# A change to a kernel

A Trainium2 kernel in raw Bass. Each change is traced through the code before it is run; then its result is given, and at the end why.

## The inputs

From the reference program:

~~~python
kernel_name = 'mk_xattn_seq_d2_seqx_r8_a4de69'
~~~

The reference program's inputs, by name, type and shape:

~~~text
x: float32 [4, 256, 256]
ctx_1024: float32 [4, 512, 128]
mask_BxS2_bk0: bool [4, 512]
L0_xattn_W_mem: float32 [256, 128]
L0_xattn_W_gate: float32 [256, 512]
L0_xattn_b_gate: float32 [256]
L0_xattn_norm_w: float32 [256]
L1_xattn_ln_q_g: float32 [256]
L1_xattn_ln_q_b: float32 [256]
L1_xattn_Wq: float32 [256, 1024]
L1_xattn_Wkv: float32 [128, 2048]
L1_xattn_Wo: float32 [1024, 256]
L1_xattn_attn_gate: float32 [1]
L1_xattn_ln_ff_g: float32 [256]
L1_xattn_ln_ff_b: float32 [256]
L1_xattn_W1: float32 [256, 1024]
L1_xattn_W2: float32 [1024, 256]
L1_xattn_ff_gate: float32 [1]
~~~

## The kernel

This version passes the check below. Parts that the changes do not touch are left out, as marked.

~~~python
from contextlib import ExitStack
import concourse.bass as bass
from concourse import mybir
F32 = mybir.dt.float32
F32R = mybir.dt.float32r
BF16 = mybir.dt.bfloat16
U8 = mybir.dt.uint8
I32 = mybir.dt.int32
ALU = mybir.AluOpType
ACT = mybir.ActivationFunctionType
AX_X = mybir.AxisListType.X
P = 128
BANK = 512
HI, LO = 0, 1
MASKED = -(2.0 ** 100)
RMS_EPS = 1e-6
LN_EPS = 1e-5
WARM_UP = 9
def gated_attention_block(nc, x, ctx_in, mask, w_mem, w_gate, b_gate, norm_w, lnq_g, lnq_b, wq, wkv, wo,
                          attn_gate, lnf_g, lnf_b, w1, w2, ff_gate, out):
    B, N, D = x.shape
    M, E = ctx_in.shape[1:]
    INNER = wq.shape[1]
    FF = w1.shape[1]
    DH = 64
    H = INNER // DH
    T = N // P
    KT = M // P
    K = D // P
    PAIRS = H // 2
    FM = FF // P
    HOT = KT - 1
    assert (T, KT, K, DH * 2, D, E) == (2, 4, 2, P, 2 * P, P)
    def prologue():
        yield ("wmem",)
        yield ("xT", 0)
        yield ("ctxT", 0)
        yield ("y", 0)
        yield ("scores", "ctx", 0, 0)
        yield ("exp", "ctx", 0, 0)
        yield ("norm", "ctx", 0, 0)
        yield ("weights",)
        for b in range(1, B):
            yield ("ctxT", b)
        yield ("spread", "ctx", 0, 0)
        yield ("k", "hot", 0)
        yield ("k", "hot", 1)
        yield ("splitq", 0)
        yield ("u", 0)
        yield ("k", "hot", 2)
        yield ("k", "hot", 3)
        yield ("gate", 0)
        yield ("fuse", 0)
        yield ("rms", 0)
        yield ("k", "hot", 4)
        yield ("xT", 1)
        yield ("x1", 0)
        yield ("ln1", 0)
        yield ("k", "hot", 5)
        yield ("splitq", 1)
        yield ("mask",)
        yield ("xhat", 0)
        yield ("k", "hot", 6)
        yield ("y", 1)
        yield ("tiles",)
        yield ("k", "hot", 7)
        yield ("v", "hot", 0, 0)
        yield ("v", "hot", 0, 1)
        yield ("scores", "ctx", 1, 0)
        yield ("exp", "ctx", 1, 0)
        yield ("xhT", 0)
        yield ("norm", "ctx", 1, 0)
        yield ("flag",)
        yield ("v", "hot", 1, 0)
        yield ("v", "hot", 1, 1)
        yield ("q", 0, 0)
        yield ("splito", 0)
        yield ("splito", 1)
    def body(nt):
        units = 4 * nt
        def between(b, slot):
            more = b + 1 < B
            if slot == 0:
                before = [("spread", "ctx", b + 1, 0)] if more else [("h2T", 0, 0), ("x2hat", 1)]
                before.append(("q", b, 1))
                if nt == 1 and b == 0:
                    before += [("v", "hot", s, h) for s in (2, 3) for h in range(2)]
                after = [("u", b + 1)] if more else []
            elif slot == 1:
                before = [("gate", b + 1)] if more else [("q", b, 2), ("h2T", 0, 1)]
                after = [("fuse", b + 1), ("q", b, 2), ("rms", b + 1)] if more else []
            elif slot == 2:
                before = [("x1", b + 1), ("ln1", b + 1), ("q", b, 3)] if more else [("q", b, 3)]
                after = [("xhat", b + 1)] if more else [("x2hat", 2)]
                if b + 2 < B:
                    before.append(("xT", b + 2))
                elif more:
                    after.append(("split1", 0))
            else:
                before = [("xhT", b + 1)] if more else []
                after = [("q", b + 1, 0)] if more else []
                if b + 2 < B:
                    before = [("y", b + 2)] + before
                    after = [("scores", "ctx", b + 2, 0), ("exp", "ctx", b + 2, 0), ("norm", "ctx", b + 2, 0)] + after
                elif more:
                    before.append(("x2hat", 0))
                    after.append(("split1", 1))
                else:
                    after.append(("split2", 0))
            return before, after
        held = None
        owed = None
        def use():
            yield ("av", *held)
        for b in range(B):
            if nt > 1:
                if held:
                    yield ("spread", "head", *held)
                    if owed:
                        yield ("wo", *owed)
                    yield from use()
                    owed, held = (held[0], held[1] // nt), None
                for pair in range(PAIRS):
# ... lines 124 to 174 left out
    with ExitStack() as stack:
        def sb(name, shape, dt=F32):
            return stack.enter_context(nc.sbuf_tensor(name, shape, dt))
        def sem(name):
            return stack.enter_context(nc.semaphore(name))
        def psum(name, shape):
            return stack.enter_context(nc.psum_tensor(name, shape, F32))
        ident = sb("ident", [P, P])
# ... lines 183 to 187 left out
        tile_any = sb("tile_any", [B * KT, 1])
# ... lines 189 to 193 left out
        ctxT = sb("ctxT", [P, B, M])
# ... lines 195 to 224 left out
        RING = 4
# ... lines 226 to 245 left out
        h2T_pair = nc.alloc_sbuf_tensor_at("h2T_pair", [P, 2, K, 2 * N], F32R, offset=l0_start)
        w1_parts = [nc.alloc_sbuf_tensor_at(n, [P, 2048], F32R, offset=at)
                    for n, at in (("w1_hi", ctx_start), ("w1_lo", gate_start))]
        bank = [psum(f"bank{i}", [P, BANK]) for i in range(8)]
        GEN, PROJ, SC, SPREAD, CONTEXT = bank[0:2], bank[2], bank[3:5], bank[5:7], bank[7]
# ... lines 251 to 258 left out
        const_ready = sem("const_ready")
        flag_ready = sem("flag_ready")
        warm_ready = sem("warm_ready")
        flag_step = sem("flag_step")
        pool_step = sem("pool_step")
        gates_ready = sem("gates_ready")
        out_done = sem("out_done")
        pe = {k: sem(f"pe_{k}") for k in ("xT", "ctxT", "gatew", "gatem", "mask", "y", "scores", "spread",
                                          "u", "gate", "xhT", "k", "v", "q", "av", "wo", "h2T", "ff1", "ff2")}
        act = {k: sem(f"act_{k}") for k in ("xT", "y", "exp", "spread", "u", "tanh", "square", "xhT", "k", "v", "o",
                                            "h2T", "gelu", "geluhi", "wsplit", "gatew", "wmem", "bgate", "mask")}
        dve = {k: sem(f"dve_{k}") for k in ("xT", "u", "ctxT", "gatew", "wmem", "bgate", "negmax", "rcp", "spread",
                                            "gated", "ms", "ve", "xhat", "xhT", "k", "v", "q", "o", "wo",
                                            "ve2", "x2hat", "h2T", "gelu", "out", "wsplit", "mask")}
        pool = {k: sem(f"pool_{k}") for k in ("rms", "rstd", "probs", "rstd2", "wsplit", "scaled", "affine")}
        PRO = list(prologue())
        plans = {nt: PRO + list(body(nt)) for nt in (1, KT)}
        def counts(nt):
            seen, place = {}, {}
            for st in plans[nt]:
                seen[st[0]] = seen.get(st[0], 0) + 1
                place[st] = seen[st[0]]
            return place
        class Path:
            def __init__(self, nt):
                self.nt = nt
                self.plan = plans[nt]
                self.at = counts(nt)
                self.units = 4 * nt
                self.heads = 4 // nt
                self.general = []
                for st in self.plan:
                    n = {"xT": 1, "ctxT": 1, "weights": 4, "y": 1, "u": 1, "gate": 2, "xhT": 1, "k": 1,
                         "v": 1, "q": 1, "h2T": 1, "ff1": 1, "ff2": 1}.get(st[0], 0)
                    self.general += [(st, i) for i in range(n)]
                self.use = {key: n for n, key in enumerate(self.general)}
                self.all_scores = T * sum(st[0] == "scores" for st in self.plan)
                assert self.all_scores % RING == 0
            def bank(self, st, i=0):
                return GEN[self.use[(st, i)] % len(GEN)]
            def bank_free(self, st, i=0):
                n = self.use[(st, i)] - len(GEN)
                if n < 0:
                    return []
                old, j = self.general[n]
                c = self.at[old]
                return {
                    "xT": [(dve["xT"], c)], "ctxT": [(dve["ctxT"], c)], "weights": [(dve["gatew"], j + 1)],
                    "y": [(act["y"], c)], "u": [(dve["u"], c)], "gate": [(dve["gated"], T * (c - 1) + j + 1)],
                    "xhT": [(dve["xhT"], c)], "k": [(dve["k"], c), (act["k"], c)],
                    "v": [(act["v"], (c + 1) // 2)] if c % 2 else [(dve["v"], c // 2)],
                    "q": [(dve["q"], c)], "h2T": [(dve["h2T"], c)],
                    "ff1": [(act["gelu"], c)], "ff2": [(dve["out"], c)],
                }[old[0]]
            def score_no(self, kind, b, u, t):
                return T * (self.at[("scores", kind, b, u)] - 1) + t
            @staticmethod
            def split_no(st):
                return 2 * ("splitq", "splito", "split1", "split2").index(st[0]) + st[1] + 1
            def last_unit(self, pair):
                return (2 * pair + 1) // self.heads
            def quads(self, b, u):
                return 4 * b + (u + 1) // self.nt
            def keys_of(self, b):
                return "hot" if self.nt == 1 else b
        paths = {nt: Path(nt) for nt in (1, KT)}
        def cols_of(st):
            return slice(st[1] * 1024, (st[1] + 1) * 1024)
        def split_matmul(bank_ap, lhs, rhs, start, stop):
            for n, (a, c) in enumerate(((HI, HI), (HI, LO), (LO, HI))):
                last = nc.tensor.matmul(bank_ap, lhs(a), rhs(c), start=start and n == 0, stop=stop and n == 2)
            return last
        def spread_to(eng, path, st, t):
            kind, b, u = st[1:]
            if kind == "ctx":
                if b:
                    eng.wait_ge(pe["u"], b)
                return ctx_probsT[:, :, t * P:(t + 1) * P]
            unit = b * path.units + u
            if unit >= 2:
                eng.wait_ge(pe["av"], unit - 1)
            return probsT[:, unit % 2, :, t * P:(t + 1) * P]
        def x2hat_buf(b):
            return xhat if b % 2 else fused
        def mem_view(part):
            return gate_mem_pair[:, part, D:2 * D].rearrange("e (p k) -> e k p", k=K)
        def mem_bank(bank_ap):
            return bank_ap[:, 0:D].rearrange("e (k p) -> e k p", k=K)
        block = stack.enter_context(nc.Block())
        @block.sync
        def _(sp):
            def load(dst, src, s):
                sp.dma_start(dst, src).then_inc(s, 16)
            def load_x(b):
                load(x_sb[:, b * T:(b + 1) * T, :], x[b].rearrange("(t p) d -> p t d", p=P), x_in[b])
            def load_ctx(b):
                load(ctx_sb[:, b * KT:(b + 1) * KT, :], ctx_in[b].rearrange("(t p) e -> p t e", p=P), ctx_in_sem[b])
# ... lines 356 to 389 left out
        def _(gp):
            nc.gpsimd.memset(ident[:, :], 0.0).then_inc(pool_step, 1)
            nc.gpsimd.memset(ones_row[:, :], 1.0).then_inc(const_ready, 1)
            nc.gpsimd.memset(ones_bf[:, :], 1.0).then_inc(const_ready, 1)
# ... lines 394 to 399 left out
            nc.gpsimd.memset(k_split[DH:P, :, :, 0, :], 0.0).then_inc(const_ready, 1)
            def run(path, plan):
                for st in plan:
                    c = path.at[st]
# ... lines 404 to 448 left out
            run(paths[1], PRO)
            gp.wait_ge(flag_ready, 1)
            short = gp.value_load(short_flag[0:1, 0:1], min_val=0, max_val=1)
            with gp.If(short == 1):
# ... lines 453 to 456 left out
        def _(sc):
            sc.dma_start(ctx_sb[:, 0:KT, :], ctx_in[0].rearrange("(t p) e -> p t e", p=P)).then_inc(ctx_in_sem[0], 16)
            def run(path, plan):
                for st in plan:
                    kind, c = st[0], path.at[st]
                    if kind == "xT":
                        b = st[1]
                        sc.wait_ge(pe["xT"], c)
                        if b:
                            sc.wait_ge(pe["gate"], T * b)
                        nc.scalar.copy(xT_pair[:, HI, :, :], path.bank(st)[:, :].rearrange("p (k n) -> p k n", k=K)
                                       ).then_inc(act["xT"], 1)
                    elif kind == "mask":
                        sc.wait_ge(w_in["mask"], 32)
# ... lines 471 to 514 left out
                    elif kind == "u":
                        sc.wait_ge(pe["u"], c)
                        if c > 1:
                            sc.wait_ge(pe["gate"], T * (c - 1))
                        nc.scalar.copy(uT_pair[:, HI, :], path.bank(st)[:, 0:N]).then_inc(act["u"], 1)
                    elif kind == "gate":
                        for t in range(T):
                            sc.wait_ge(pe["gate"], T * (c - 1) + t + 1)
                            if c > 1:
                                sc.wait_ge(act["square"], c - 1)
# ... lines 525 to 532 left out
                    elif kind == "xhT":
                        sc.wait_ge(pe["xhT"], c)
                        if c > 1:
                            sc.wait_ge(pe["q"], path.at[("q", st[1] - 1, 3)])
                        nc.scalar.copy(xhT_pair[:, HI, :, :], path.bank(st)[:, :].rearrange("p (k n) -> p k n", k=K)
                                       ).then_inc(act["xhT"], 1)
                    elif kind == "k":
                        sc.wait_ge(pe["k"], c)
# ... lines 541 to 550 left out
                    elif kind == "av":
                        b, u = st[1:]
                        if (u + 1) % path.nt == 0:
# ... lines 554 to 557 left out
                            nc.scalar.copy(oT_pair[:, HI, (g - 1) % 2, :, :],
                                           CONTEXT[:, :].rearrange("p (j n) -> p j n", j=2)).then_inc(act["o"], 1)
                    elif kind == "splitq":
                        sc.wait_ge(w_in["wq"], 16)
# ... lines 562 to 570 left out
                    elif kind == "split2":
                        sc.wait_ge(w_in["w2"], 16)
                        sc.wait_ge(pe["q"], path.at[("q", B - 1, 3)])
                        nc.scalar.copy(wq_pair[:, HI, cols_of(st)], stage[:, cols_of(st)]).then_inc(act["wsplit"], 1)
                    elif kind == "h2T":
# ... lines 576 to 579 left out
                        else:
                            sc.wait_ge(pe["gate"], T * B)
                        nc.scalar.copy(h2T_pair[:, HI, :, half * N:(half + 1) * N],
                                       path.bank(st)[:, :].rearrange("p (k n) -> p k n", k=K)
# ... lines 584 to 601 left out
            run(paths[1], PRO)
            sc.wait_ge(flag_ready, 1)
            short = sc.value_load(short_flag[0:1, 0:1], min_val=0, max_val=1)
            with sc.If(short == 1):
# ... lines 606 to 609 left out
        def _(ve_):
            def chain(ins):
                flag_count[0] += 1
                ins.then_inc(flag_step, 1)
                ve_.wait_ge(flag_step, flag_count[0])
            flag_count = [0]
            def tile_stats(b):
                for t in range(T):
                    last = nc.vector.bn_stats(stats[:, t, :], x_sb[:, b * T + t, :])
                chain(last)
            def aggregate(dst, at):
                for t in range(T):
                    last = nc.vector.bn_aggr(dst[:, at + t, :], stats[:, t, :])
                chain(last)
            def run(path, plan):
                for st in plan:
                    kind, c = st[0], path.at[st]
                    if kind == "xT":
                        ve_.wait_ge(act["xT"], c)
                        nc.vector.tensor_tensor(xT_pair[:, LO, :, :],
                                                path.bank(st)[:, :].rearrange("p (k n) -> p k n", k=K),
                                                xT_pair[:, HI, :, :].bitcast(F32), ALU.subtract
                                                ).then_inc(dve["xT"], 1)
                    elif kind == "u":
                        ve_.wait_ge(act["u"], c)
                        nc.vector.tensor_tensor(uT_pair[:, LO, :], path.bank(st)[:, 0:N],
                                                uT_pair[:, HI, :].bitcast(F32), ALU.subtract).then_inc(dve["u"], 1)
                    elif kind == "ctxT":
                        ve_.wait_ge(pe["ctxT"], c)
                        nc.vector.tensor_copy(ctxT[:, st[1], :], path.bank(st)[:, :]).then_inc(dve["ctxT"], 1)
                    elif kind == "weights":
                        ve_.wait_ge(act["gatew"], 1)
                        nc.vector.tensor_tensor(gate_xT_pair[:, LO, :, :],
                                                path.bank(st, 0)[:, :].rearrange("p (k n) -> p k n", k=K),
                                                gate_xT_pair[:, HI, :, :].bitcast(F32), ALU.subtract
                                                ).then_inc(dve["gatew"], 1)
                        ve_.wait_ge(pe["gatew"], 2)
                        nc.vector.tensor_copy(gate_cT[:, :, :], path.bank(st, 1)[:, :].rearrange("p (k n) -> p k n", k=K)
                                              ).then_inc(dve["gatew"], 1)
                        ve_.wait_ge(act["gatew"], 2)
                        nc.vector.tensor_tensor(mem_view(LO), mem_bank(path.bank(st, 2)),
                                                mem_view(HI).bitcast(F32), ALU.subtract).then_inc(dve["gatew"], 1)
                        ve_.wait_ge(act["gatew"], 3)
                        nc.vector.tensor_tensor(gate_mem_pair[:, LO, 0:D], path.bank(st, 3)[:, 0:D],
                                                gate_mem_pair[:, HI, 0:D].bitcast(F32), ALU.subtract
                                                ).then_inc(dve["gatew"], 1)
                        ve_.wait_ge(act["bgate"], 2)
                        nc.vector.tensor_tensor(bgate_pair[:, LO, :], bgate_row, bgate_pair[:, HI, :].bitcast(F32),
                                                ALU.subtract).then_inc(dve["bgate"], 1)
                    elif kind == "mask":
                        ve_.wait_ge(w_in["mask"], 32)
                        nc.vector.reduce_max(tile_any[:, :], mask_tiles[:, :], AX_X).then_inc(dve["mask"], 1)
                    elif kind == "flag":
                        ve_.wait_ge(pe["mask"], 1)
                        any_v = PROJ[0:1, 0:B * KT].rearrange("a (b t) -> a b t", t=KT)
                        chain(nc.vector.reduce_max(flag_work[:, 0:B], any_v[:, :, 0:HOT], AX_X))
                        chain(nc.vector.tensor_scalar(flag_work[:, B:2 * B], flag_work[:, 0:B], -1.0, 1.0,
                                                      ALU.mult, ALU.add))
                        chain(nc.vector.tensor_tensor(flag_work[:, 2 * B:3 * B], flag_work[:, B:2 * B],
                                                      any_v[:, :, HOT], ALU.mult))
                        nc.vector.tensor_reduce(short_flag[:, :], flag_work[:, 2 * B:3 * B], AX_X, ALU.min
                                                ).then_inc(flag_ready, 1)
                    elif kind == "wmem":
                        ve_.wait_ge(act["wmem"], 1)
                        nc.vector.tensor_tensor(wmem_pair[:, LO, :, :], wmem_sb[:, :, :],
                                                wmem_pair[:, HI, :, :].bitcast(F32), ALU.subtract
                                                ).then_inc(dve["wmem"], 1)
                    elif kind == "scores":
                        for t in range(T):
                            n = path.score_no(*st[1:], t)
                            r, hb = n % RING, (path.heads if st[1] == "head" else 1)
                            ve_.wait_ge(pe["scores"], n + 1)
                            nc.vector.tensor_reduce(neg_max[:, r, 0:hb],
                                                    SC[n % 2][:, :].rearrange("p (h k) -> p h k", h=hb),
                                                    AX_X, ALU.max, negate=True).then_inc(dve["negmax"], 1)
                    elif kind == "norm":
                        for t in range(T):
                            n = path.score_no(*st[1:], t)
                            r, hb = n % RING, (path.heads if st[1] == "head" else 1)
                            ve_.wait_ge(act["exp"], n + 1)
                            nc.vector.reciprocal(row_rcp[:, r, 0:hb], row_sum[:, r, 0:hb]).then_inc(dve["rcp"], 1)
                    elif kind == "spread":
                        n = path.score_no(*st[1:], 1)
                        ve_.wait_ge(pe["spread"], n + 1)
                        nc.vector.tensor_copy(spread_to(ve_, path, st, 1),
                                              SPREAD[n % 2][:, :].rearrange("p (j n) -> p j n", j=4)
                                              ).then_inc(dve["spread"], 1)
                    elif kind == "gate":
                        for t in range(T):
                            ve_.wait_ge(act["tanh"], T * (c - 1) + t + 1)
# ... lines 700 to 725 left out
                    elif kind == "xhat":
                        b = st[1]
                        ve_.wait_ge(pool["rstd"], c)
                        if c > 1:
                            ve_.wait_ge(pe["xhT"], c - 1)
                        for t in range(T):
                            last = nc.vector.tensor_scalar(xhat[:, t, :], x_sb[:, b * T + t, :], mean_var[:, t, 0:1],
                                                           rstd[:, t:t + 1], ALU.subtract, ALU.mult)
                        last.then_inc(dve["xhat"], 1)
                    elif kind == "xhT":
                        ve_.wait_ge(act["xhT"], c)
                        nc.vector.tensor_tensor(xhT_pair[:, LO, :, :],
                                                path.bank(st)[:, :].rearrange("p (k n) -> p k n", k=K),
                                                xhT_pair[:, HI, :, :].bitcast(F32), ALU.subtract
                                                ).then_inc(dve["xhT"], 1)
                    elif kind == "k":
                        ve_.wait_ge(pe["k"], c)
# ... lines 743 to 775 left out
                    elif kind == "split1":
                        ve_.wait_ge(act["wsplit"], path.split_no(st))
                        ve_.wait_ge(pe["gate"], T * B)
                        nc.vector.tensor_tensor(w1_parts[LO][:, cols_of(st)], stage[:, cols_of(st)],
                                                w1_parts[HI][:, cols_of(st)].bitcast(F32), ALU.subtract
# ... lines 781 to 801 left out
                    elif kind == "x2hat":
                        b = st[1]
                        ve_.wait_ge(pool["rstd2"], path.at[("ln2", b)])
                        if c > 2:
                            ve_.wait_ge(pe["h2T"], c - 2)
                        elif c == 2:
                            ve_.wait_ge(pe["xhT"], B)
                        else:
                            ve_.wait_ge(act["square"], B)
# ... lines 811 to 837 left out
            before = flag_count[0]
            ve_.wait_ge(flag_ready, 1)
            short = ve_.value_load(short_flag[0:1, 0:1], min_val=0, max_val=1)
            with ve_.If(short == 1):
# ... lines 842 to 846 left out
        def _(te):
            def free(path, st, i=0):
                for s, v in path.bank_free(st, i):
                    te.wait_ge(s, v)
            def run(path, plan):
                for st in plan:
                    kind, c = st[0], path.at[st]
                    if kind == "xT":
                        b = st[1]
                        te.wait_ge(x_in[b], 16)
                        free(path, st)
                        for k in range(K):
                            for t in range(T):
                                last = nc.tensor.transpose(path.bank(st)[:, k * N + t * P:k * N + (t + 1) * P],
                                                           x_sb[:, b * T + t, k:D:K], ident[:, :])
                        last.then_inc(pe["xT"], 1)
                    elif kind == "ctxT":
                        b = st[1]
                        te.wait_ge(ctx_in_sem[b], 16)
                        free(path, st)
                        for j in range(KT):
                            last = nc.tensor.transpose(path.bank(st)[:, j * P:(j + 1) * P], ctx_sb[:, b * KT + j, :],
                                                       ident[:, :])
                        last.then_inc(pe["ctxT"], 1)
                    elif kind == "weights":
                        te.wait_ge(w_in["wgate"], 16)
                        for i in range(2):
                            free(path, st, i)
                            for k in range(K):
                                for dt in range(K):
                                    last = nc.tensor.transpose(
                                        path.bank(st, i)[:, k * D + dt * P:k * D + (dt + 1) * P],
                                        wgate_sb[:, dt, i * D + k:(i + 1) * D:K], ident[:, :])
                            last.then_inc(pe["gatew"], 1)
                        free(path, st, 2)
                        for k in range(K):
                            last = nc.tensor.transpose(path.bank(st, 2)[:, k * P:(k + 1) * P], wmem_sb[:, k, :],
                                                       ident[:, :])
                        last.then_inc(pe["gatew"], 1)
                        te.wait_ge(dve["gatew"], 2)
                        free(path, st, 3)
                        for k in range(K):
                            last = nc.tensor.matmul(path.bank(st, 3)[:, 0:D], wmem_sb[:, k, :], gate_cT[:, k, :],
                                                    start=k == 0, stop=k == K - 1)
                        last.then_inc(pe["gatem"], 1)
                    elif kind == "tiles":
                        te.wait_ge(dve["mask"], 1)
                        nc.tensor.matmul(PROJ[0:1, 0:B * KT], tile_any[:, :], ident[0:B * KT, 0:B * KT], start=True,
                                         stop=True).then_inc(pe["mask"], 1)
                    elif kind == "y":
                        if c == 1:
                            te.wait_ge(dve["wmem"], 1)
                        te.wait_ge(dve["xT"], c)
                        free(path, st)
                        for k in range(K):
                            last = split_matmul(path.bank(st)[:, 0:N], lambda a: wmem_pair[:, a, k, :],
                                                lambda a: xT_pair[:, a, k, :], k == 0, k == K - 1)
                        last.then_inc(pe["y"], 1)
                    elif kind == "scores":
                        what, b, u = st[1:]
                        for t in range(T):
                            n = path.score_no(what, b, u, t)
                            if n >= 2:
                                te.wait_ge(act["exp"], n - 1)
                            toks = slice(t * P, (t + 1) * P)
                            if what == "ctx":
                                if t == 0:
                                    te.wait_ge(act["y"], path.at[("y", b)])
                                    te.wait_ge(dve["ctxT"], path.at[("ctxT", b)])
                                last = nc.tensor.matmul(SC[n % 2][:, :], yT[:, toks], ctxT[:, b, :],
                                                        start=True, stop=True)
                            else:
                                if t == 0:
                                    te.wait_ge(dve["q"], path.at[("q", b, (u * path.heads) // 4)])
                                    if u == 0:
                                        keys = path.at[("k", path.keys_of(b), PAIRS - 1)]
                                        te.wait_ge(act["k"], keys)
                                        te.wait_ge(dve["k"], keys)
                                        te.wait_ge(const_ready, 6)
                                if path.nt == 1:
                                    kept = mask_bias[0:1, b * M + HOT * P:b * M + (HOT + 1) * P]
                                    bias = kept.rearrange("a (h k) -> a h k", h=1).to_broadcast([1, 4, P])
                                    nc.tensor.matmul(SC[n % 2][:, :].rearrange("p (h k) -> p h k", h=4),
                                                     ones_bf[0:1, :], bias, start=True, stop=False)
                                    for i in range(2):
                                        last = nc.tensor.matmul(
                                            SC[n % 2][:, i * 2 * P:(i + 1) * 2 * P], q_sb[:, 2 * u + i, toks],
                                            k_split[:, 2 * u + i, b, :, :], start=False, stop=i == 1)
                                else:
                                    nc.tensor.matmul(SC[n % 2][:, :], ones_bf[0:1, :],
                                                     mask_bias[0:1, b * M:(b + 1) * M], start=True, stop=False)
                                    last = nc.tensor.matmul(
                                        SC[n % 2][:, :].rearrange("p (s k) -> p s k", s=KT), q_sb[:, u // 2, toks],
                                        k_split[:, u // 2, :, u % 2, :], start=False, stop=True)
                            last.then_inc(pe["scores"], 1)
                    elif kind == "spread":
# ... lines 943 to 961 left out
                    elif kind == "gate":
# ... lines 963 to 966 left out
                        for t in range(T):
# ... lines 968 to 975 left out
                            for k in range(K):
                                last = split_matmul(out_b[:, 0:D], lambda a: xT_pair[:, a, k, toks],
                                                    lambda a: gate_xT_pair[:, a, k, :], False, k == K - 1)
                            last.then_inc(pe["gate"], 1)
                    elif kind in ("xhT", "h2T"):
                        te.wait_ge(pool["affine"], c if kind == "xhT" else B + c)
                        free(path, st)
                        normed = xhat if kind == "xhT" else x2hat_buf(c - 1)
                        for k in range(K):
                            for t in range(T):
                                last = nc.tensor.transpose(path.bank(st)[:, k * N + t * P:k * N + (t + 1) * P],
                                                           normed[:, t, k:D:K], ident[:, :])
                        last.then_inc(pe[kind], 1)
                    elif kind == "k":
                        b, pair = st[1:]
                        if c == 1:
                            te.wait_ge(w_in["wkv"], 16)
                            te.wait_ge(dve["ctxT"], B)
                        free(path, st)
                        keys = ctxT[:, :, HOT * P:M] if b == "hot" else ctxT[:, b, :]
                        nc.tensor.matmul(
                            path.bank(st)[:, :].rearrange("p (s n) -> p s n", s=KT) if b == "hot"
                            else path.bank(st)[:, :],
                            wkv_sb[:, pair * P:(pair + 1) * P], keys, start=True, stop=True).then_inc(pe["k"], 1)
                    elif kind == "v":
                        b, s, h = st[1:]
                        free(path, st)
                        keys = ctxT[:, s, HOT * P:M] if b == "hot" else ctxT[:, b, s * P:(s + 1) * P]
                        nc.tensor.matmul(path.bank(st)[:, :], keys,
                                         wkv_sb[:, INNER + h * BANK:INNER + (h + 1) * BANK],
                                         start=True, stop=True).then_inc(pe["v"], 1)
                    elif kind == "q":
                        b, j = st[1:]
                        if j == 0:
                            te.wait_ge(dve["xhT"], path.at[("xhT", b)])
                            if b == 0:
                                te.wait_ge(dve["wsplit"], 2)
                        free(path, st)
                        for i in range(2):
                            pair = slice((2 * j + i) * P, (2 * j + i + 1) * P)
                            for k in range(K):
                                last = split_matmul(path.bank(st)[:, i * N:(i + 1) * N],
                                                    lambda a: wq_p[:, a, k, pair], lambda a: xhT_pair[:, a, k, :],
                                                    k == 0, k == K - 1)
                        last.then_inc(pe["q"], 1)
                    elif kind == "av":
                        b, u = st[1:]
                        m = path.at[("spread", "head", b, u)]
                        unit = b * path.units + u
                        te.wait_ge(act["spread"], m)
                        te.wait_ge(dve["spread"], m)
                        if u == 0:
                            values = path.at[("v", path.keys_of(b), KT - 1, 1)] // 2
                            te.wait_ge(act["v"], values)
                            te.wait_ge(dve["v"], values)
                        if u % path.nt == 0:
                            done = path.quads(b, u) - (1 if path.nt == 1 else 0)
                            if done:
                                te.wait_ge(dve["o"], done)
                        if path.nt == 1:
                            for h in range(4):
                                head, half = 4 * u + h, h % 2
                                last = nc.tensor.matmul(
                                    CONTEXT[half * DH:(half + 1) * DH, (h // 2) * N:(h // 2 + 1) * N],
                                    v_sb[:, b, head * DH:(head + 1) * DH], probsT[:, unit % 2, h, :],
                                    start=True, stop=True)
                        else:
                            half, col = u % 2, (u % 4) // 2
                            for s in range(KT):
                                last = nc.tensor.matmul(
                                    CONTEXT[half * DH:(half + 1) * DH, col * N:(col + 1) * N],
                                    v_sb[:, s, u * DH:(u + 1) * DH], probsT[:, unit % 2, s, :],
                                    start=s == 0, stop=s == KT - 1)
                        last.then_inc(pe["av"], 1)
                    elif kind == "wo":
                        b, g = st[1:]
                        te.wait_ge(dve["o"], c)
                        if b == 0 and g == 0:
                            te.wait_ge(pool["wsplit"], 2)
                        if b and g == 0:
                            te.wait_ge(dve["wo"], b)
                        for t in range(T):
                            toks = slice(t * P, (t + 1) * P)
                            for i in range(2):
                                last = split_matmul(PROJ[:, t * D:(t + 1) * D],
                                                    lambda a: oT_pair[:, a, (c - 1) % 2, i, toks],
                                                    lambda a: wo_p[:, a, 2 * g + i, :],
                                                    g == 0 and t == 0 and i == 0, g == 3 and t == T - 1 and i == 1)
                        last.then_inc(pe["wo"], 1)
                    elif kind == "ff1":
                        f, m = st[1:]
                        if m == 0:
                            te.wait_ge(dve["h2T"], 2 * (f + 1))
                            if f == 0:
                                te.wait_ge(dve["wsplit"], 4)
                        free(path, st)
                        for k in range(K):
                            last = split_matmul(path.bank(st)[:, :], lambda a: w1_p[a][:, k, m * P:(m + 1) * P],
                                                lambda a: h2T_pair[:, a, k, :], k == 0, k == K - 1)
                        last.then_inc(pe["ff1"], 1)
                    elif kind == "ff2":
                        f, i = st[1:]
                        toks = slice(i * P, (i + 1) * P)
                        if i == 0 and f == 0:
                            te.wait_ge(dve["wsplit"], 6)
                        free(path, st)
                        for m in range(FM):
                            if i == 0:
# ... lines 1084 to 1088 left out
            for _ in range(WARM_UP):
                nc.tensor.matmul(CONTEXT[:, :], warm[:, 0:P], warm[:, :], start=True, stop=True)
            te.wait_ge(const_ready, 3)
            run(paths[1], PRO)
            te.wait_ge(flag_ready, 1)
            te.wait_ge(act["mask"], 1)
            short = te.value_load(short_flag[0:1, 0:1], min_val=0, max_val=1)
            with te.If(short == 1):
                run(paths[1], paths[1].plan[len(PRO):])
            with te.Else():
                run(paths[KT], paths[KT].plan[len(PRO):])
_INS = ['x', 'ctx_1024', 'mask_BxS2_bk0', 'L0_xattn_W_mem', 'L0_xattn_W_gate', 'L0_xattn_b_gate', 'L0_xattn_norm_w',
        'L1_xattn_ln_q_g', 'L1_xattn_ln_q_b', 'L1_xattn_Wq', 'L1_xattn_Wkv', 'L1_xattn_Wo', 'L1_xattn_attn_gate',
        'L1_xattn_ln_ff_g', 'L1_xattn_ln_ff_b', 'L1_xattn_W1', 'L1_xattn_W2', 'L1_xattn_ff_gate']
def kernel(**inputs):
# ... lines 1104 to 1109 left out
    for name in _INS:
        a = _np.ascontiguousarray(inputs[name])
        arrays[f"in_{name}_dram"] = a
        args.append(nc.dram_tensor(f"in_{name}_dram", a.shape, _mybir.dt.from_np(a.dtype), kind="ExternalInput").ap())
    shape = inputs['x'].shape
    args.append(nc.dram_tensor("out_0_dram", shape, _mybir.dt.float32, kind="ExternalOutput").ap())
# ... lines 1116 to 1119 left out
~~~

## The check

Each version is built for the chip and then run in the instruction-level simulator with its race detector on. The run must end, and the outputs must be finite and agree with the reference within bounds. A version can fail by a data race, a semaphore race, a deadlock, NaN or inf, wrong values, a read of memory that it has not written, or a refusal by the build. The simulator fills memory that was never written with NaN and refuses most reads of bytes that still belong to an earlier tile. The race detector takes semaphore waits and drains, with what follows from them, as order. Queue order serves between TensorE's matmuls and transposes, except in the row-tile case below; on another engine it does not order a compute instruction's write after an earlier compute instruction's read, whatever the distance. It also counts as data races, when nothing orders them, two engines on one PSUM bank and 32-partition quadrant, reads included; two matmuls from different row tiles of one tiling mode into one bank and quadrant; and two Pool instructions in which different Q7 cores both read or both write the same 16 partitions, the cores being counted from each operand's start partition. A wait on an engine's compute instruction covers its earlier compute instructions. Most reads of SBUF or PSUM bytes last written under another tensor's name are refused, padding included.

## Change 1, to the kernel above

~~~diff
--- before.py
+++ after.py
@@ -286,24 +286,31 @@
                 self.at = counts(nt)
                 self.units = 4 * nt
                 self.heads = 4 // nt
-                self.general = []
-                for st in self.plan:
-                    n = {"xT": 1, "ctxT": 1, "weights": 4, "y": 1, "u": 1, "gate": 2, "xhT": 1, "k": 1,
+                self.uses = []
+                self.use, last_use, turn = {}, {}, 0
+                for at, st in enumerate(self.plan):
+                    n = {"xT": 1, "ctxT": 1, "weights": 4, "tiles": 1, "y": 1, "u": 1, "gate": 2, "xhT": 1, "k": 1,
                          "v": 1, "q": 1, "h2T": 1, "ff1": 1, "ff2": 1}.get(st[0], 0)
-                    self.general += [(st, i) for i in range(n)]
-                self.use = {key: n for n, key in enumerate(self.general)}
+                    banks = GEN + [PROJ, CONTEXT] if at < len(PRO) else GEN
+                    for i in range(n):
+                        here = banks[turn % len(banks)]
+                        self.use[(st, i)] = len(self.uses)
+                        self.uses.append((here, last_use.get(here.name)))
+                        last_use[here.name] = (st, i)
+                        turn += 1
+                self.last_use = last_use
                 self.all_scores = T * sum(st[0] == "scores" for st in self.plan)
                 assert self.all_scores % RING == 0
             def bank(self, st, i=0):
-                return GEN[self.use[(st, i)] % len(GEN)]
+                return self.uses[self.use[(st, i)]][0]
             def bank_free(self, st, i=0):
-                n = self.use[(st, i)] - len(GEN)
-                if n < 0:
-                    return []
-                old, j = self.general[n]
+                before = self.uses[self.use[(st, i)]][1]
+                return self.was_read(*before) if before else []
+            def was_read(self, old, j):
                 c = self.at[old]
                 return {
                     "xT": [(dve["xT"], c)], "ctxT": [(dve["ctxT"], c)], "weights": [(dve["gatew"], j + 1)],
+                    "tiles": [(flag_ready, 1)],
                     "y": [(act["y"], c)], "u": [(dve["u"], c)], "gate": [(dve["gated"], T * (c - 1) + j + 1)],
                     "xhT": [(dve["xhT"], c)], "k": [(dve["k"], c), (act["k"], c)],
                     "v": [(act["v"], (c + 1) // 2)] if c % 2 else [(dve["v"], c // 2)],
@@ -661,7 +668,7 @@
                         nc.vector.reduce_max(tile_any[:, :], mask_tiles[:, :], AX_X).then_inc(dve["mask"], 1)
                     elif kind == "flag":
                         ve_.wait_ge(pe["mask"], 1)
-                        any_v = PROJ[0:1, 0:B * KT].rearrange("a (b t) -> a b t", t=KT)
+                        any_v = path.bank(("tiles",))[0:1, 0:B * KT].rearrange("a (b t) -> a b t", t=KT)
                         chain(nc.vector.reduce_max(flag_work[:, 0:B], any_v[:, :, 0:HOT], AX_X))
                         chain(nc.vector.tensor_scalar(flag_work[:, B:2 * B], flag_work[:, 0:B], -1.0, 1.0,
                                                       ALU.mult, ALU.add))
@@ -891,7 +898,8 @@
                         last.then_inc(pe["gatem"], 1)
                     elif kind == "tiles":
                         te.wait_ge(dve["mask"], 1)
-                        nc.tensor.matmul(PROJ[0:1, 0:B * KT], tile_any[:, :], ident[0:B * KT, 0:B * KT], start=True,
+                        free(path, st)
+                        nc.tensor.matmul(path.bank(st)[0:1, 0:B * KT], tile_any[:, :], ident[0:B * KT, 0:B * KT], start=True,
                                          stop=True).then_inc(pe["mask"], 1)
                     elif kind == "y":
                         if c == 1:
@@ -1028,6 +1036,9 @@
                             values = path.at[("v", path.keys_of(b), KT - 1, 1)] // 2
                             te.wait_ge(act["v"], values)
                             te.wait_ge(dve["v"], values)
+                        if b == 0 and u == 0:
+                            for s, v in path.was_read(*path.last_use[CONTEXT.name]):
+                                te.wait_ge(s, v)
                         if u % path.nt == 0:
                             done = path.quads(b, u) - (1 if path.nt == 1 else 0)
                             if done:
@@ -1052,6 +1063,8 @@
                         te.wait_ge(dve["o"], c)
                         if b == 0 and g == 0:
                             te.wait_ge(pool["wsplit"], 2)
+                            for s, v in path.was_read(*path.last_use[PROJ.name]):
+                                te.wait_ge(s, v)
                         if b and g == 0:
                             te.wait_ge(dve["wo"], b)
                         for t in range(T):
~~~

### Trace

1. The hunks in diff order.
 - `Path.__init__`: `general` is replaced by `uses`, `use`, `last_use` and `turn`. Prologue steps now rotate over four banks (`GEN[0]`, `GEN[1]`, `PROJ`, `CONTEXT`) and body steps over `GEN`. `"tiles"` becomes a counted step.
 - `bank`, `bank_free`, `was_read`: the bank and its previous user come from `uses`. A `"tiles"` entry returns `(flag_ready, 1)`.
 - VectorE `flag`: `any_v` reads `path.bank(("tiles",))`.
 - TensorE `tiles`: adds `free(path, st)` and writes `path.bank(st)[0:1, 0:B*KT]`.
 - TensorE `av`: at b=0, u=0 it waits for the last general reader of `CONTEXT`.
 - TensorE `wo`: at b=0, g=0 it waits for the last general reader of `PROJ`.

2. Rotation by hand. The `k` "hot" output is viewed with `s=KT` while its keys are `ctxT[:, :, HOT*P:M]` with B in that place, so B = 4. Residues 0, 1, 2, 3 of `turn` mean GEN0, GEN1, PROJ, CONTEXT.
 - xT0 0, ctxT0 1, y0 2, weights 3 to 6, ctxT1..3 7 to 9, k0 10, k1 11.
 - u0 12, k2 13, k3 14, gate0 15 and 16, k4 17, xT1 18, k5 19, k6 20, y1 21.
 - tiles 22 (PROJ), k7 23 (CONTEXT), v(0,0) 24, v(0,1) 25, xhT0 26 (PROJ), v(1,0) 27 (CONTEXT), v(1,1) 28, q(0,0) 29 (GEN1).
 - The body starts at turn 30 on GEN0.

3. Early turns: does a new tenant of PROJ or CONTEXT meet old data?
 - The `WARM_UP` matmuls write `CONTEXT` with no reader. The first tenant there is weights i=0, also written by TensorE, so queue order is enough between the two, provided the warm tile uses all the rows (its shape is left out).
 - weights i=3 on PROJ follows y0 and waits `act["y"] >= 1`.
 - ctxT1 on CONTEXT follows weights i=0 and waits `dve["gatew"] >= 1`, which VectorE posts only after `act["gatew"] >= 1`, so both readers are done.

4. Middle turns.
 - gate0 t=0 on CONTEXT follows k1 and waits `dve["k"] >= 2` and `act["k"] >= 2`. gate0 t=1 on GEN0 follows u0 and waits `dve["u"] >= 1`.
 - xT1 on PROJ follows k3 and waits for both k counters at 4.
 - Wider rotation drops some implicit waits, for example gate0 formerly waiting on k2 and k3. Whether gate's operands have their own waits lies in lines 963 to 975, which are left out, so that is not decided here.

5. Operand legality of the new `tiles` write. The output is a one-row slice of an fp32 bank, the same shape as before, only selected by `path.bank(st)`. At turn 22 that is PROJ itself. Its `free` follows xT1 and waits `dve["xT"] >= 2`; VectorE reaches xT1 ahead of `mask` and `flag`, and `dve["xT"]` covers the ScalarE copy through `act["xT"]`. That wait can be met.

6. Who waits on tiles? The next tenant of turn 22's bank is turn 26, `("xhT", 0)`. The distance is four turns (k7, v(0,0), v(0,1), xhT0), so it does not depend on B. TensorE's `xhT` branch calls `free(path, st)`, hence `was_read(("tiles",), 0)`, which gives `te.wait_ge(flag_ready, 1)` ahead of the transposes that post `pe["xhT"]`.

7. Can `flag_ready` reach 1 by then? Its increment is the last instruction of VectorE's `flag` branch: `nc.vector.tensor_reduce(short_flag[:, :], ...).then_inc(flag_ready, 1)`. The prologue order is `("exp", "ctx", 1, 0)`, `("xhT", 0)`, `("norm", "ctx", 1, 0)`, `("flag",)`. Every compute engine walks that one list, so VectorE handles xhT0 before flag.
 - VectorE at xhT0: `ve_.wait_ge(act["xhT"], c)` with c = 1.
 - ScalarE at xhT0: `sc.wait_ge(pe["xhT"], c)` with c = 1, then it posts `act["xhT"]`.
 - TensorE at xhT0: waits `flag_ready >= 1`, then would post `pe["xhT"]`.
 - VectorE would post `flag_ready` only after passing xhT0.
 This is a closed ring: TensorE on VectorE's flag, VectorE on ScalarE's copy, ScalarE on TensorE's transpose.

8. Is there a way out of the ring? The printed `flag_ready` increment is the only one visible, and the engines' waits after the prologue only read it. VectorE's wait sits in its in-order stream, so `flag` cannot be reached past it. In the old code `tiles` took PROJ outside the rotation, and xhT0 waited on an earlier `v` or `k` reader instead, so no such edge existed. The ring exists on every schedule.

9. Remaining hunks.
 - `av`: the last general user of CONTEXT is v(1,0), with c = 3, which gives `act["v"] >= 2`. ScalarE has that step in the prologue, so apart from the ring of step 7 the wait can be met.
 - `wo`: the last general user of PROJ is xhT0, which gives `dve["xhT"] >= 1`. It is sound as an order, but that count is never reached because of step 7.
 - Body turns use GEN only, and `last_use` keyed by bank name carries the previous tenant across the boundary: turn 30 on GEN0 follows v(1,1), c = 4, which gives `dve["v"] >= 2`.
 - All dictionary entries in `was_read` are computed eagerly, but only from semaphores and integers, so none fails.

10. Weighing. The ring in step 7 is certain and falls in the prologue, before any output is written. The dropped implicit waits of step 4 are only possible faults, behind lines that are left out. The forecast is a deadlock: TensorE stops at xhT0 waiting for `flag_ready`, and VectorE and ScalarE stop behind it.

Verdict before the run: it deadlocks (chance of passing: 3 in 100).

### Result

The version deadlocked.

~~~text
DeadlockException: Deadlock detected!
simulate(): machine quiescent with 25 timeline(s) still parked — deadlock:
  core 0 I-131: parked on SemWait { wait: SyncWait { sync_type: semaphore, id: 172, ant_name: Some("dve_rcp"), wait_mode: sem_ge_imm, wait_value: Some(3), wait_reg: None }, receive_overhead_ns: 35 }
  core 0 I-2393: parked on SemWait { wait: SyncWait { sync_type: semaphore, id: 153, ant_name: Some("act_xhT"), wait_mode: sem_ge_imm, wait_value: Some(1), wait_reg: None }, receive_overhead_ns: 7 }
[cut]
~~~

## Trying a fix

Step 7 found this ring: the parked act_xhT >= 1 is VectorE's wait at ("xhT", 0); dve_rcp >= 3 is the unreached norm behind it. The other 23 waits are cut. VectorE must reach ("flag",) before ("xhT", 0); reordering the prologue keeps all four banks in rotation.

~~~diff
--- before.py
+++ after.py
@@ -69,7 +69,7 @@
         yield ("scores", "ctx", 1, 0)
         yield ("exp", "ctx", 1, 0)
+        yield ("flag",)
         yield ("xhT", 0)
         yield ("norm", "ctx", 1, 0)
-        yield ("flag",)
         yield ("v", "hot", 1, 0)
         yield ("v", "hot", 1, 1)
~~~

The flag step needs only pe["mask"], which TensorE posts at tiles, before xhT0, so flag_ready can reach 1 and the ring opens. The flag step takes no general bank and adds no counted use, so turns and counts stay; flag_step still rises in VectorE's order. The remaining risk is a race hidden by the deadlock, where the wider rotation dropped an implicit wait that left-out lines relied on, at gate0 for instance. Passing is the likelier outcome. Chance of passing: 77 in 100.

The patched version passed the check.

The pass confirms that the ring was the only fault the check meets, though the patched version was not run on a chip. The patch cures it: all four banks stay in the prologue's rotation and TensorE keeps its wait on `flag_ready`. What it gives up is that VectorE's `flag` chain now stands ahead of its `xhT` subtract. The forecast's race at `gate0`, a guess at left-out lines, did not show.

## Why change 1 failed

The rule comes from the code: an in-order engine cannot post the release of a bank after a wait that needs the bank's next tenant. Before the change `tiles` used `PROJ` outside the rotation, so `xhT` never waited for `flag_ready`. A chip would hang too (not run): the Trainium skill's page on debugging hangs names unsatisfiable semaphore waits as a cause.

The trace in hindsight. The forecast was right, by the real cause. Step 7 decided it, on steps 2 and 6. The recounted turns 0 to 29 hold, as do the waits `dve["xT"] >= 2`, `act["v"] >= 2` and `dve["v"] >= 2`.

Step 3 rested on the unseen shape of the warm tile, and step 4 on gate lines left out. Both places stand unchanged in the patched version, so the pass closes those doubts for the simulator. Step 9's `wo` wait on `dve["xhT"]` also stands there and is met once the ring is gone.

To carry over. When a scratch result joins a rotating pool of banks, find the next tenant of its bank and check that the reader's release comes, in that reader's own instruction stream, before any wait that depends on that tenant.
